# A change to a kernel

A Trainium2 kernel in raw Bass. Each change is traced through the code before it is run; then its result is given, and at the end why.

## The inputs

The reference program's inputs, by name, type and shape:

~~~text
x: float32 [8, 256, 512]
ctx_2048: float32 [8, 256, 512]
L0_xattn_Wi: float32 [1536, 16]
L0_xattn_bi: float32 [16]
L0_xattn_Wf: float32 [1536, 16]
L0_xattn_bf: float32 [16]
L0_xattn_ln_scale: float32 [512]
L0_ffn_w_gate: float32 [2048, 512]
L0_ffn_w_up: float32 [2048, 512]
L0_ffn_w_down: float32 [512, 2048]
~~~

## The kernel

This version passes the check below. Parts that the changes do not touch are left out, as marked.

~~~python
import concourse.bass as bass
from concourse import mybir
from contextlib import ExitStack
F32 = mybir.dt.float32
BF16 = mybir.dt.bfloat16
I32 = mybir.dt.int32
FP8 = mybir.dt.float8e4
ALU = mybir.AluOpType
ACT = mybir.ActivationFunctionType
AX = mybir.AxisListType
P = 128
B, S, E = 8, 256, 512
NH, DH = 16, 32
HC = E // P
HPC = P // DH
NCH = S // P
# ... lines 17 to 19 left out
MXB = 32
VW = DH + 1
SPLIT = 3
DROW = 32
GK = 2 * NH
UN = 1024
# ... lines 26 to 29 left out
NEG = -1e30
D_MAX = 1e18
EXPO = 0x7F800000
W_UNIT = 2.0 ** -4
INV_W = float(252 << 23)
W_SLOPE = 2.0 ** 22 * 0.8125
W_BASE = 2.0 ** 23 * 0.5625 * W_UNIT
W_LOW = -6.0 * W_UNIT
W_HIGH = (2.0 ** 23 * 2.1875 + 6.0) * W_UNIT
INV_A = float((254 - 4) << 23)
ACT_MAX = 7.5 * 2.0 ** -6
W_OUT = 1.0 / (4.0 * W_UNIT)
A_OUT = 16.0
PW = 1024
# ... lines 44 to 50 stand in the diff
    def at(self, step, k):
        return step * self.per + k + 1
    def two_back(self, step, k):
        first = isinstance(step, int) and step == 0
        return self.at(step, max(k - 1, 0) if first else k - 1)
    def unit(self, w):
        return self.at(w, 1)
    def unit_before(self, w, n):
        return self.at(0, 0) if isinstance(w, int) and w < n else self.at(w, 1 - n)
class Chain:
    def __init__(self, eng, sem, per):
        self.eng, self.sem, self.per = eng, sem, per
        self.base = self.k = self.before = 0
    def link(self, ins):
        self.tag(ins)
        self.wait()
# ... lines 67 to 69 left out
    def wait(self):
        self.eng.wait_ge(self.sem, self.base + self.k)
    def enter(self, rounds):
        if self.k:
            self.before, self.k = self.k, 0
        self.base = rounds * self.per + self.before
    def again(self):
        assert self.k == self.per, self.k
        self.k = 0
    def leave(self, rounds):
        self.base, self.k = self.before + rounds * self.per, 0
def kernel_body(nc, x, ctx_in, wi, bi, wf, bf, ln_scale, w_gate, w_up, w_down,
# ... lines 82 to 91 left out
    with ExitStack() as st:
        def sb(name, shape, dt=F32):
            return st.enter_context(nc.sbuf_tensor(name, shape, dt))
        def sem(name):
            return st.enter_context(nc.semaphore(name))
        def stage(name, per=1):
            stages.append(Stage(sem(name), per))
            return stages[-1]
        x1_dram = nc.dram_tensor("x1_scratch", [TILES, P, E], F32, kind="Internal").ap()
        gs_dram = nc.dram_tensor("gate_split_scratch", [2 * SPLIT, P, S], BF16, kind="Internal").ap()
# ... lines 102 to 116 stand in the diff
        qTa = sb("qTa", [P, B, HC, S])
        kTa = sb("kTa", [P, B, HC, S])
# ... lines 119 to 123 left out
        sq = early_part(0).rearrange("p c (h d) -> p c h d", d=DH)
# ... lines 125 to 133 left out
        gT = sb("gT", [P, NCH + 1, P])
        movt = sb("movt", [P, HPC, HC * P], BF16)
# ... lines 136 to 149 stand in the diff
        ng = CT[1][:, 0:S]
        fc, nms, e2, wj, g5 = mn, ab, ig, f2, ab[:, 0:P]
        spl = hf[:, :, :, :].rearrange("p c h d -> p (c h d)")[:, 0:SPLIT * S].bitcast(BF16) \
            .rearrange("p (s t) -> p s t", t=S)
        sm = sb("sm", [P, 5, NCH, NH])
        st2 = sb("st2", [P, NCH, 6])
        mv2 = sb("mv2", [P, NCH, 2])
        rs2 = sb("rs2", [P, NCH])
# ... lines 158 to 163 left out
        x8 = sb("x8", [P, NCH * E], FP8)
        xc = sb("xc", [P, NCH * E], BF16)
        xd = xc
        wraw = [sb(f"wraw{u}", [P, UN]) for u in range(2)]
        wy = [sb(f"wy{u}", [P, UN]) for u in range(2)]
        wm = [sb(f"wm{u}", [P, UN]) for u in range(2)]
        wq = [sb(f"wq{u}", [P, UN], BF16) for u in range(2)]
        wam = [sb(f"wam{u}", [P, UB]) for u in range(2)]
        ws4 = [sb(f"ws4{u}", [P, UB]) for u in range(2)]
        winv = [sb(f"winv{u}", [P, UB]) for u in range(2)]
        pam = sb("pam", [P, PB])
# ... lines 175 to 189 left out
        psA = st.enter_context(nc.psum_tensor("psA", [P, HPC, 512], F32))
        psB = [st.enter_context(nc.psum_tensor(f"psB{i}", [P, 512], F32)) for i in range(2)]
        psC = [st.enter_context(nc.psum_tensor(f"psC{i}", [P, 512], F32)) for i in range(2)]
# ... lines 193 to 202 left out
        dve_ffn_step = sem("dve_ffn_step")
# ... lines 204 to 209 stand in the diff
        mv_ready = stage("mv_ready")
# ... lines 211 to 234 left out
        wT_ev = stage("wT_ev")
# ... lines 236 to 242 left out
        qs_ready = stage("qs_ready")
# ... lines 244 to 249 left out
        h_done = stage("h_done", 8)
        inter_done = stage("inter_done")
# ... lines 252 to 257 stand in the diff
        x1_st = sem("x1_st")
# ... lines 259 to 264 left out
        xqT_ev = stage("xqT_ev")
# ... lines 266 to 282 left out
        def spread(ap, n, width=MXB):
            return ap.unsqueeze(2).broadcast_to([P, n, width])
        def settle(eng):
            eng.sem_inc(waits_carried, 1)
        def pipeline(chain, eng, step):
            step(0, 0, 0, True, False)
            with eng.Fori(0, B // 2 - 1) as i:
                for q in range(2):
                    if chain and q == 0:
                        chain.enter(i)
                    step(2 * i + q + 1, 1 - q, i + q, False, False)
                if chain:
# ... lines 295 to 300 stand in the diff
        @block.sync
        def _(sp):
# ... lines 303 to 317 left out
            for k in range(2):
                sp.dma_start(wgt[:, :, NH * k:NH * (k + 1)], (wi_v, wf_v)[k]).then_inc(const_ld, 16)
# ... lines 320 to 435 left out
        def _(gp):
# ... lines 437 to 439 left out
            nc.gpsimd.affine_select(out=ident[:, :], in_=ident[:, :], compare_op=ALU.not_equal, fill=1.0,
                                    base=0, pattern=[[-1, P]], channel_multiplier=1).then_inc(pool_init, 1)
            gp.wait_ge(pool_init, 2)
            nc.gpsimd.tensor_copy(identb[:, :], ident[:, :]).then_inc(pool_init, 1)
            ch = Chain(gp, pool_pre_step, 2 * POOL_PRE)
# ... lines 445 to 450 left out
            def x_rsqrt(b):
                gp.wait_ge(mv_ready.sem, mv_ready.at(b, 1))
                gp.wait_ge(qn_ready.sem, qn_ready.at(b, 0))
                rsqrt(ch, rs1[:, :], mv[:, :, 1], rt1[:, :], mv[:, :, 0], nm1[:, :],
                      nb1[:, :]).then_inc(rs_ready.sem, 1)
            def scale_w(w, p):
                gp.wait_ge(inv_ready.sem, inv_ready.unit(w))
                gp.wait_ge(wn_ready.sem, wn_ready.unit_before(w, 2))
                settle(gp)
                nc.gpsimd.tensor_tensor(blocks(wy[p][:, :]), blocks(wraw[p][:, :]), spread(winv[p][:, :], UB),
# ... lines 461 to 468 stand in the diff
                    for s in range(SPLIT):
                        if done:
                            gp.wait_ge(hot_step, done)
                        nc.gpsimd.affine_select(out=hot[:, :], in_=hot[:, :], compare_op=ALU.not_equal, fill=1.0,
                                                base=-(DROW * slot + SPLIT + HC * s), pattern=[[-1, HC]],
                                                channel_multiplier=1).then_inc(hot_step, 1)
                        done += 1
                nc.gpsimd.tensor_tensor(cen[:, :], cen[:, :], ident[:, :], ALU.add).then_inc(pool_init, 1)
            def gate_weights():
                gp.wait_ge(const_ld, 16 * 5)
# ... lines 479 to 487 stand in the diff
            pipeline(ch, gp, pre_step)
            scale_w(B, 0)
# ... lines 490 to 499 stand in the diff
                ch.link(nc.gpsimd.tensor_tensor(hn, hn, lns[:, :].unsqueeze(1).broadcast_to([P, NCH, E]), ALU.mult))
# ... lines 501 to 504 left out
                nc.gpsimd.tensor_tensor(x1, hn, xr, ALU.add).then_inc(x1_ready.sem, 1)
# ... lines 506 to 510 left out
            def weigh(b, p):
                gp.wait_ge(gT_ev, 1)
                gp.wait_ge(vp_ready.sem, vp_ready.at(b, 1))
                gp.wait_ge(state_mm.sem, state_mm.at(b, 0))
                settle(gp)
                nc.gpsimd.tensor_tensor(vw[:, :, :].rearrange("p (i j) d -> p i j d", j=HPC),
# ... lines 517 to 547 stand in the diff
                gp.wait_ge(pT_mm.sem, pT_mm.two_back(t, h))
                settle(gp)
                nc.gpsimd.tensor_tensor(blocks(pd[h]), blocks(pc[h]),
                                        spread(ps4[h][:, :], PB), ALU.mult).then_inc(pq_ready.sem, 1)
            def add_x1(t, p, n):
# ... lines 553 to 556 left out
                nc.gpsimd.tensor_tensor(yo[p], x1r[p], ya[p], ALU.add).then_inc(y_out.sem, 1)
# ... lines 558 to 573 left out
        def _(act):
            act.preload_act_table_set("natural_log_exp_and_others")
            def x_norm(b, p):
                act.wait_ge(rs_ready.sem, rs_ready.at(b, 1))
                for c in range(NCH):
                    last = nc.scalar.activation(xt[p][:, c, :], xt[p][:, c, :], ACT.Identity, scale=rs1[:, c:c + 1],
                                                bias=nb1[:, c:c + 1])
                last.then_inc(qn_ready.sem, 1)
            def copy_T(b, k):
                act.wait_ge(tr_done.sem, tr_done.at(b, k + 1))
                for c in range(NCH):
                    last = nc.scalar.activation((qTa, kTa)[k][:, b, :, c * P:(c + 1) * P],
                                                psA[:, 2 * k + c, :].rearrange("p (i t) -> p i t", i=HC), ACT.Copy)
                last.then_inc(tr_ev.sem, 1)
            def round_const(w, p):
                act.wait_ge(pow_ready.sem, pow_ready.unit(w))
                nc.scalar.activation(wm[p][:, :], wm[p][:, :], ACT.Identity, scale=W_SLOPE,
                                     bias=wbase[:, 0:1]).then_inc(m_ready.sem, 1)
            def evac_gate_up(w, which, b):
                act.wait_ge(wT_mm.sem, wT_mm.unit(w))
                nc.scalar.activation((WgT, WuT)[which][:, :, bass.ts(b, 2 * P)],
                                     psC[1][:, :].bitcast(BF16).rearrange("p (c t) -> p c t", c=HC),
                                     ACT.Copy).then_inc(wT_ev.sem, 1)
            def evac_down(w, b):
                act.wait_ge(wT_mm.sem, wT_mm.unit(w))
# ... lines 599 to 608 stand in the diff
            act.wait_ge(dve_init, 1)
            x_norm(0, 0)
# ... lines 611 to 626 left out
            nc.scalar.activation(ab, ab, ACT.Ln, bias=ones[:, 0:1]).then_inc(ls_ready, 1)
            def copy_v(b, p, c):
                act.wait_ge(v_mm.sem, v_mm.at(b, c + 1))
                if c == 0:
                    act.wait_ge(h_done.sem, h_done.at(b - 1, 0) if not isinstance(b, int) or b else h_done.at(0, 0))
                nc.scalar.activation(vp[p][:, c, :, 0:DH], psC[0][:, :].rearrange("p (h d) -> p h d", d=DH),
                                     ACT.Copy).then_inc(vp_ready.sem, 1)
# ... lines 634 to 637 left out
            nc.scalar.activation(e2, nms, ACT.Exp).then_inc(gexp_ready, 1)
            act.wait_ge(split_ready, 1)
            nc.scalar.activation(wj[:, 0:P], ga[:, 0:P], ACT.Exp, bias=ng[:, P - 1:P]).then_inc(gexp_ready, 1)
            act.wait_ge(gexp_ready, 1)
            nc.scalar.activation(g5, ng[:, P:S], ACT.Exp, bias=gmx[:, P - 1:P]).then_inc(g5_ready, 1)
# ... lines 643 to 652 stand in the diff
                act.wait_ge(d_mm.sem, d_mm.at(b, n + 1))
                nc.scalar.activation(Dt[n % 2][:, :], psB[n % 2][:, :], ACT.Exp).then_inc(d_exp.sem, 1)
            def copy_h(b, c):
                act.wait_ge(hn_ready.sem, hn_ready.at(b, 0))
                if c == 0:
                    act.wait_ge(h_done.sem, h_done.at(b, HPC))
                else:
                    act.wait_ge(inter_done.sem, inter_done.at(b, 1))
                nc.scalar.activation(hf[:, c, :, :].rearrange("p (i j) d -> p j i d", j=HPC),
                                     psA[:, :, 0:HC * VW].rearrange("p j (i d) -> p j i d", d=VW),
                                     ACT.Copy).then_inc(h_ev.sem, 1)
            def square(b):
                act.wait_ge(h_ev.sem, h_ev.at(b, 2))
                act.wait_ge(x1_ready.sem, x1_ready.at(b, 0))
                nc.scalar.activation(sq, hf[:, :, :, 0:DH], ACT.Square).then_inc(sq_ready.sem, 1)
            def x1_norm(b):
                act.wait_ge(rs2_ready.sem, rs2_ready.at(b, 1))
                act.wait_ge(xc_ready.sem, xc_ready.at(b, 0))
                for c in range(NCH):
                    last = nc.scalar.activation(xn[:, c, :], x1[:, c, :], ACT.Identity, scale=rs2[:, c:c + 1],
                                                bias=nb2[:, c:c + 1])
                last.then_inc(xn_ready.sem, 1)
            def evac_xq(b):
# ... lines 676 to 713 stand in the diff
                nc.scalar.activation(sg, psA[:, 0:PC, :].rearrange("p a b -> p (a b)"), ACT.Silu,
                                     scale=W_OUT * A_OUT).then_inc(silu_done.sem, 1)
            def pT_copy(t, h):
                act.wait_ge(down_done.sem, down_done.two_back(t, h))
                act.wait_ge(pT_mm.sem, pT_mm.at(t, h + 1))
                nc.scalar.activation(pTs[h], psB[h][:, :].bitcast(BF16), ACT.Copy).then_inc(pT_ev.sem, 1)
            def y_copy(t, p):
                act.wait_ge(down_done.sem, down_done.at(t, 2))
                act.wait_ge(y_out.sem, y_out.at(t, 0))
                nc.scalar.activation(ya[p], psC[p][:, :], ACT.Copy,
                                     scale=(W_OUT * A_OUT) ** 2).then_inc(y_ev.sem, 1)
            def tile(t, p):
                for h in range(2):
# ... lines 727 to 735 stand in the diff
            evac_xq(B - 1)
            with act.Fori(0, TILES // 2 - 1) as i:
# ... lines 738 to 740 left out
                pT_copy(TILES - 1, h)
# ... lines 742 to 750 stand in the diff
            ve.wait_ge(dve_gate_step, 2)
            for j in range(HPC):
# ... lines 753 to 758 left out
            ch = Chain(ve, dve_pre_step, 2 * DVE_PRE)
# ... lines 760 to 765 left out
            def w_front(w, p, n):
                ve.wait_ge(w_ld[p], 16 * n + 16)
                ch.link(reduce_blocks(blocks(wraw[p][:, :]), wam[p][:, :]))
                ch.link(power(wam[p][:, :], ws4[p][:, :]))
                inverse(ws4[p][:, :], winv[p][:, :], INV_W).then_inc(inv_ready.sem, 1)
            def w_pow(w, p):
                ve.wait_ge(y_ready.sem, y_ready.unit(w))
                nc.vector.tensor_scalar(wm[p][:, :].bitcast(I32), wy[p][:, :].bitcast(I32), EXPO, None,
                                        ALU.bitwise_and).then_inc(pow_ready.sem, 1)
            def w_round(w, p):
                ve.wait_ge(m_ready.sem, m_ready.unit(w))
                ch.link(nc.vector.scalar_tensor_tensor(out=wy[p][:, :], in0=wy[p][:, :], scalar=W_LOW, in1=wm[p][:, :],
                                                       op0=ALU.max, op1=ALU.add))
                ve.wait_ge(wT_mm.sem, wT_mm.unit_before(w, 2))
                nc.vector.scalar_tensor_tensor(out=wq[p][:, :], in0=wy[p][:, :], scalar=W_HIGH, in1=wm[p][:, :],
                                               op0=ALU.min, op1=ALU.subtract).then_inc(wn_ready.sem, 1)
            def w_back(w, p):
                ve.wait_ge(wn_ready.sem, wn_ready.unit(w))
                nc.vector.tensor_tensor(blocks(wq[p][:, :]), blocks(wq[p][:, :]), spread(ws4[p][:, :], UB),
# ... lines 785 to 790 stand in the diff
                ve.wait_ge(st_ready.sem, st_ready.at(b, 1))
                ve.wait_ge(rs_ready.sem, rs_ready.at(b, 0))
                settle(ve)
                for c in range(NCH):
# ... lines 795 to 806 stand in the diff
            pipeline(ch, ve, pre_step)
            ch = Chain(ve, dve_gate_step, 0)
# ... lines 809 to 814 left out
            ve.wait_ge(hot_step, 2 * NCH * SPLIT)
            nc.vector.tensor_copy(movt[:, :, :].rearrange("p j (i t) -> p j i t", t=P),
                                  hot[:, :].unsqueeze(1).unsqueeze(3).broadcast_to([P, HPC, HC, P])).then_inc(tables_ready, 1)
# ... lines 818 to 824 stand in the diff
            ch.link(nc.vector.tensor_scalar(ng, gmx, -1.0, None, ALU.mult))
            nc.vector.tensor_tensor(nms, ng, fc, ALU.subtract).then_inc(decay_ready, 1)
# ... lines 827 to 832 left out
            ch.wait()
# ... lines 834 to 837 left out
            w_pow(B + 1, 1)
# ... lines 839 to 847 stand in the diff
                ve.wait_ge(h_ev.sem, h_ev.at(b, 2))
                ch.tag(nc.vector.scalar_tensor_tensor(out=sm[:, 0], in0=n, scalar=-1.0, in1=n, op0=ALU.mult, op1=ALU.max))
                ve.wait_ge(sq_ready.sem, sq_ready.at(b, 1))
                ch.wait()
# ... lines 852 to 855 left out
                nc.vector.scalar_tensor_tensor(out=sm[:, 0], in0=sm[:, 1], scalar=EPS, in1=sm[:, 1],
                                               op0=ALU.mult, op1=ALU.mult)
                ch.link(nc.vector.reduce_sum(sm[:, 2], sq, AX.X))
                nc.vector.scalar_tensor_tensor(out=sm[:, 3], in0=sm[:, 2], scalar=1.0 / DH, in1=sm[:, 0],
                                               op0=ALU.mult, op1=ALU.add).then_inc(hv_ready.sem, 1)
            def head_norm(b):
# ... lines 862 to 868 stand in the diff
                for c in range(NCH):
# ... lines 870 to 875 left out
            def x1_round(b):
                flat = xn.rearrange("p c e -> p (c e)")
                ve.wait_ge(xn_ready.sem, xn_ready.at(b, 1))
                ch.link(reduce_blocks(blocks(flat), xam[:, :]))
                ve.wait_ge(xq_ready.sem, xq_ready.at(b, 0))
# ... lines 881 to 885 left out
                ve.wait_ge(xqT_mm.sem, xqT_mm.at(b, 0))
                settle(ve)
# ... lines 888 to 921 stand in the diff
            head_var(B - 1)
            head_norm(B - 1)
            fch = Chain(ve, dve_ffn_step, 2 * FFN_LINKS)
            def pair(t, h):
                ve.wait_ge(silu_done.sem, silu_done.at(t, h + 1))
                ve.wait_ge(up_done.sem, up_done.at(t, h + 1))
                nc.vector.tensor_tensor(pr, sg, psA[:, PC:2 * PC, :].rearrange("p a b -> p (a b)"),
                                        ALU.mult).then_inc(p_ready.sem, 1)
                ve.wait_ge(p_ready.sem, p_ready.at(t, h + 1))
                fch.link(reduce_blocks(blocks(pr), pam[:, :]))
                ve.wait_ge(pq_ready.sem, pq_ready.two_back(t, h))
                fch.link(power(pam[:, :], ps4[h][:, :]))
                inverse(ps4[h][:, :], pinv[:, :], INV_A).then_inc(s4_ready.sem, 1)
                ve.wait_ge(s4_ready.sem, s4_ready.at(t, h + 1))
# ... lines 936 to 955 left out
        def _(pe):
# ... lines 957 to 992 left out
            def w_transpose(w, p, order):
                pe.wait_ge(wT_ev.sem, wT_ev.unit_before(w, 1))
                pe.wait_ge(wq_ready.sem, wq_ready.unit(w))
                dst = psC[1][:, :].bitcast(BF16)
                for s, d in order:
                    last = nc.tensor.transpose(dst[:, d * P:(d + 1) * P], wq[p][:, s * P:(s + 1) * P], identb[:, :])
                last.then_inc(wT_mm.sem, 1)
            rows_order = [(t * HC + c, c * 2 + t) for c in range(HC) for t in range(2)]
# ... lines 1001 to 1028 left out
            def state(b):
                pe.wait_ge(ctc_ld, 16 * b + 16)
                pe.wait_ge(vp_ready.sem, vp_ready.at(b, 2))
                pe.wait_ge(vw_ready.sem, vw_ready.at(b, 1))
                for h in range(NH):
                    i4, j = divmod(h, HPC)
                    last = nc.tensor.matmul(psC[0][DH * j:DH * (j + 1), i4 * VW:(i4 + 1) * VW],
                                            ctc[:, DH * h:DH * (h + 1)], vw[:, h, :], start=True, stop=True)
                last.then_inc(state_mm.sem, 1)
            def qk(b, c):
                pe.wait_ge(h_ev.sem, h_ev.at(b, c))
                settle(pe)
                for i4 in range(HC):
                    for j in range(HPC):
                        r = slice(DH * j, DH * (j + 1))
                        last = nc.tensor.matmul(psA[:, j, i4 * P:(i4 + 1) * P], kTa[r, b, i4, c * P:(c + 1) * P],
                                                qTa[r, b, i4, c * P:(c + 1) * P], start=True, stop=True)
                        if i4 == HC - 1:
                            last.then_inc(qk_done.sem, 1)
            def decay(b, p, n):
                c, j = divmod(n, HPC)
                if n == 0:
                    pe.wait_ge(d_ld, 16 * NCH * (1 + SPLIT) * b + 16 * NCH * (1 + SPLIT))
# ... lines 1052 to 1058 stand in the diff
            def heads(b, p, n):
                c, j = divmod(n, HPC)
                if j == 0:
# ... lines 1062 to 1077 stand in the diff
                pe.wait_ge(xq_ready.sem, xq_ready.at(b, 1))
                dst = psC[1][:, :].bitcast(BF16)
                for k in range(NCH * HC):
# ... lines 1081 to 1119 stand in the diff
            pe.wait_ge(gexp_ready, 2)
            for k in range(NCH + 1):
                src = e2[:, k * P:(k + 1) * P] if k < NCH else wj[:, 0:P]
# ... lines 1123 to 1134 stand in the diff
                pe.wait_ge(silu_done.sem, silu_done.at(t, h))
                for a in range(PC):
# ... lines 1137 to 1164 left out
            def tile(t, b, q):
                for h in range(2):
                    p_transpose(t - 1, h)
                    gate(t, b, q, h)
                    up(t, b, q, h)
# ... lines 1170 to 1179 stand in the diff
            with pe.Fori(0, TILES // 2 - 1) as i:
                for p in range(2):
# ... lines 1182 to 1205 left out
~~~

## The check

Each version is built for the chip and then run in the instruction-level simulator with its race detector on. The run must end, and the outputs must be finite and agree with the reference within bounds. A version can fail by a data race, a semaphore race, a deadlock, NaN or inf, wrong values, a read of memory that it has not written, or a refusal by the build. The simulator fills memory that was never written with NaN and refuses most reads of bytes that still belong to an earlier tile.

## Change 1, to the kernel above

~~~diff
--- before.py
+++ after.py
@@ -44,7 +44,7 @@
 PC = PW // E
 PK = PW // P
 PB = PW // MXB
-DVE_PRE, DVE_LINKS, FFN_LINKS, POOL_PRE, POOL_LINKS = 3, 15, 6, 2, 3
+DVE_PRE, DVE_LINKS, FFN_LINKS, POOL_PRE, POOL_LINKS = 3, 15, 6, 2, 6
 class Stage:
     def __init__(self, sem, per):
         self.sem, self.per = sem, per
@@ -102,15 +102,13 @@
         g5_dram = nc.dram_tensor("gate_carry_scratch", [P, P], F32, kind="Internal").ap()
         ident = sb("ident", [P, P])
         identb = sb("identb", [P, P], BF16)
-        mask = sb("mask", [P, HC, P], BF16)
+        mask = sb("mask", [P, P], BF16)
         hot = sb("hot", [P, HC], BF16)
-        wgt = sb("wgt", [P, 3 * HC, GK])
         brow = sb("brow", [1, GK])
         cen = sb("cen", [P, P])
         lns = sb("lns", [P, E])
-        mhalf = sb("mhalf", [P, NCH * NH])
+        mhalf = sb("mhalf", [P, NCH])
         wbase = sb("wbase", [P, 1])
-        ones = sb("ones", [P, S])
         WgT = sb("WgT", [P, HC, INNER], BF16)
         WuT = sb("WuT", [P, HC, INNER], BF16)
         WdT = sb("WdT", [P, IC, E], BF16)
@@ -136,14 +134,16 @@
         statt = sb("statt", [P, HPC, P], BF16)
         g5b = sb("g5b", [P, HC, P])
         ctc = sb("ctc", [P, E])
-        qs = sb("qs", [P, HC, P])
-        Sst = sb("Sst", [P, HC, VW])
+        qs = [sb(f"qs{p}", [P, HC, P]) for p in range(2)]
+        Sst = [sb(f"Sst{p}", [P, HC, VW]) for p in range(2)]
         vp = [sb(f"vp{p}", [P, NCH, NH, VW]) for p in range(2)]
         vw = sb("vw", [P, NH, VW])
         Dt = [sb(f"Dt{n}", [P, HC * P]) for n in range(2)]
-        CT = [sb(f"CT{n}", [P, HC * P]) for n in range(2)]
+        CT = [sb(f"CT{n}", [P, HC * P]) for n in range(HPC)]
         hf = sb("hf", [P, NCH, NH, VW])
-        gn = qs[:, :, :].rearrange("p (a c) t -> p a c t", a=2)
+        wgt = vw[:, :, :].rearrange("p h d -> p (h d)")[:, 0:3 * HC * GK].rearrange("p (c k) -> p c k", k=GK)
+        ones = qs[0][:, 0:NCH, :].rearrange("p a t -> p (a t)")
+        gn = qs[1][:, :, :].rearrange("p (a c) t -> p a c t", a=2)
         ig, ab = (Dt[0][:, k * S:(k + 1) * S] for k in range(2))
         mn, f2 = (Dt[1][:, k * S:(k + 1) * S] for k in range(2))
         ga, gmx = (CT[0][:, k * S:(k + 1) * S] for k in range(2))
@@ -204,6 +204,7 @@
         pool_pre_step = sem("pool_pre_step")
         pool_step = sem("pool_step")
         act_gate_step = sem("act_gate_step")
+        act_step = sem("act_step")
         x_ld = [sem(f"x_ld{p}") for p in range(2)]
         c_ld = [sem(f"c_ld{p}") for p in range(2)]
         st_ready = stage("st_ready")
@@ -252,6 +253,7 @@
         h_ev = stage("h_ev", 2)
         sq_ready = stage("sq_ready")
         hv_ready = stage("hv_ready")
+        he_ready = stage("he_ready")
         hr_ready = stage("hr_ready")
         hn_ready = stage("hn_ready")
         x1_ready = stage("x1_ready")
@@ -295,6 +297,20 @@
                     chain.again()
             if chain:
                 chain.leave(B // 2 - 1)
+            step(B - 1, 1, B // 2 - 1, False, True)
+        def pipeline2(chain, eng, step):
+            step(0, 0, 0, True, False)
+            step(1, 1, 0, False, False)
+            with eng.Fori(0, B // 2 - 2) as i:
+                for q in range(2):
+                    if chain and q == 0:
+                        chain.enter(i)
+                    step(2 * i + q + 2, q, i + 1, False, False)
+                if chain:
+                    chain.again()
+            if chain:
+                chain.leave(B // 2 - 2)
+            step(B - 2, 0, B // 2 - 1, False, False)
             step(B - 1, 1, B // 2 - 1, False, True)
         def after(p, n):
             return 1 - p, n + p
@@ -461,8 +477,8 @@
                                         ALU.mult).then_inc(y_ready.sem, 1)
             def tables():
                 gp.wait_ge(dve_init, 1)
-                nc.gpsimd.affine_select(out=mask[:, :, :], in_=mask[:, :, :], compare_op=ALU.is_ge, fill=NEG,
-                                        base=0, pattern=[[0, HC], [1, P]],
+                nc.gpsimd.affine_select(out=mask[:, :], in_=mask[:, :], compare_op=ALU.is_ge, fill=NEG,
+                                        base=0, pattern=[[1, P]],
                                         channel_multiplier=-1).then_inc(tables_ready, 1)
                 done = 0
                 for slot in range(2 * NCH):
@@ -479,9 +495,9 @@
                 nc.gpsimd.tensor_tensor(wgt[:, HC:2 * HC, :], wgt[:, HC:2 * HC, :], wgt[:, 2 * HC:3 * HC, :],
                                         ALU.add).then_inc(wgt_ready, 1)
             def pre_step(b, p, n, first, last):
+                if not last:
+                    x_rsqrt(b + 1)
                 scale_w(b, p)
-                if not last:
-                    x_rsqrt(b + 1)
             x_rsqrt(0)
             tables()
             gate_weights()
@@ -490,10 +506,13 @@
             scale_w(B + 1, 1)
             ch = Chain(gp, pool_step, 2 * POOL_LINKS)
             def head_rsqrt(b):
-                gp.wait_ge(hv_ready.sem, hv_ready.at(b, 1))
-                nc.gpsimd.tensor_tensor(sm[:, 4, :, :].rearrange("p c h -> p (c h)"),
-                                        sm[:, 3, :, :].rearrange("p c h -> p (c h)"), mhalf[:, :],
-                                        ALU.pow).then_inc(hr_ready.sem, 1)
+                var, guess, half, root = (sm[:, k] for k in (3, 4, 2, 0))
+                gp.wait_ge(he_ready.sem, he_ready.at(b, 1))
+                ch.link(nc.gpsimd.tensor_tensor(half, guess, guess, ALU.mult))
+                ch.link(nc.gpsimd.tensor_tensor(half, half, var, ALU.mult))
+                settle(gp)
+                ch.link(nc.gpsimd.tensor_scalar(half, half, -0.5, 1.5, ALU.mult, ALU.add))
+                nc.gpsimd.tensor_tensor(root, guess, half, ALU.mult).then_inc(hr_ready.sem, 1)
             def residual(b):
                 hn = sq.rearrange("p c h d -> p c (h d)")
                 gp.wait_ge(hn_ready.sem, hn_ready.at(b, 1))
@@ -517,31 +536,35 @@
                                         vp[p][:, 0, :, :].rearrange("p (i j) d -> p i j d", j=HPC),
                                         gT[:, NCH, bass.ts(b, NH)].rearrange("p (j i) -> p i j", i=HC).unsqueeze(3)
                                         .broadcast_to([P, HC, HPC, VW]), ALU.mult).then_inc(vw_ready.sem, 1)
-            def carry_q(b):
+            def carry_q(b, p):
                 gp.wait_ge(g5b_ld, 16 * HPC * b + 16 * HPC)
-                gp.wait_ge(inter_done.sem, inter_done.at(b, 0))
+                if not (isinstance(b, int) and b < 2):
+                    gp.wait_ge(inter_done.sem, inter_done.at(b, -1))
                 settle(gp)
-                nc.gpsimd.tensor_tensor(qs[:, :, :], qTa[:, b, :, P:S], g5b[:, :, :], ALU.mult).then_inc(qs_ready.sem, 1)
+                nc.gpsimd.tensor_tensor(qs[p][:, :, :], qTa[:, b, :, P:S], g5b[:, :, :], ALU.mult).then_inc(qs_ready.sem, 1)
             def back_x(b):
                 gp.wait_ge(xc_ready.sem, xc_ready.at(b, 1))
                 settle(gp)
                 nc.gpsimd.tensor_tensor(blocks(xd[:, :]), blocks(xc[:, :]), spread(xs4[:, :], XB),
                                         ALU.mult).then_inc(xq_ready.sem, 1)
             def step(b, p, n, first, last):
+                if not first:
+                    head_rsqrt(b - 1)
                 if not last:
                     scale_w(2 * b + B + 2, 0)
                 if not first:
-                    head_rsqrt(b - 1)
                     residual(b - 1)
+                if not last:
+                    weigh(b + 1, 1 - p)
+                    carry_q(b + 1, 1 - p)
+                if not first:
                     x1_rsqrt(b - 1)
                 if not last:
                     scale_w(2 * b + B + 3, 1)
-                    weigh(b + 1, 1 - p)
-                    carry_q(b + 1)
                 if not first:
                     back_x(b - 1)
             weigh(0, 0)
-            carry_q(0)
+            carry_q(0, 0)
             pipeline(ch, gp, step)
             def back_p(t, h):
                 gp.wait_ge(q_ready.sem, q_ready.at(t, h + 1))
@@ -599,10 +622,10 @@
                 nc.scalar.activation(WdT[:, bass.ts(b, 2), :].rearrange("p a b -> p (a b)"), psC[1][:, :].bitcast(BF16),
                                      ACT.Copy).then_inc(wT_ev.sem, 1)
             def pre_step(b, p, n, first, last):
+                if not last:
+                    x_norm(b + 1, 1 - p)
                 copy_T(b, 0)
                 copy_T(b, 1)
-                if not last:
-                    x_norm(b + 1, 1 - p)
                 round_const(b, p)
                 if not first:
                     evac_down(b - 1, b - 1)
@@ -643,10 +666,16 @@
             act.wait_ge(gT_mm, 1)
             nc.scalar.activation(gT[:, :, :].rearrange("p a t -> p (a t)"), psB[1][:, 0:(NCH + 1) * P],
                                  ACT.Copy).then_inc(gT_ev, 1)
-            def copy_state(b):
-                act.wait_ge(inter_done.sem, inter_done.at(b, 0))
+            ch = Chain(act, act_step, 2)
+            def head_power(b):
+                act.wait_ge(hv_ready.sem, hv_ready.at(b, 1))
+                ch.link(nc.scalar.activation(sm[:, 4], sm[:, 3], ACT.Ln))
+                nc.scalar.activation(sm[:, 4], sm[:, 4], ACT.Exp, scale=-0.5).then_inc(he_ready.sem, 1)
+            def copy_state(b, p):
+                if not (isinstance(b, int) and b < 2):
+                    act.wait_ge(inter_done.sem, inter_done.at(b, -1))
                 act.wait_ge(state_mm.sem, state_mm.at(b, 1))
-                nc.scalar.activation(Sst[:, :, :].rearrange("p i d -> p (i d)"), psC[0][:, 0:HC * VW],
+                nc.scalar.activation(Sst[p][:, :, :].rearrange("p i d -> p (i d)"), psC[0][:, 0:HC * VW],
                                      ACT.Copy, scale=float(DH) ** -0.5).then_inc(state_ev.sem, 1)
             def exps(b, n):
                 act.wait_ge(c_ready.sem, c_ready.at(b, max(n - 1, 0)))
@@ -676,38 +705,39 @@
                 act.wait_ge(xqT_mm.sem, xqT_mm.at(b, 1))
                 nc.scalar.activation(spent_b[:, b, 0:NCH * E], psC[1][:, :].bitcast(BF16), ACT.Copy).then_inc(xqT_ev.sem, 1)
             def step(b, p, n, first, last):
-                if not first:
-                    square(b - 1)
                 exps(b, 0)
                 exps(b, 1)
-                if not last:
-                    copy_v(b + 1, 1 - p, 0)
                 exps(b, 2)
                 exps(b, 3)
-                evac_gate_up(2 * b + B + 1, 1, b)
-                if not last:
-                    round_const(2 * b + B + 2, 0)
                 exps(b, 4)
                 copy_h(b, 0)
-                if not first:
-                    x1_norm(b - 1)
                 exps(b, 5)
+                if not first:
+                    head_power(b - 1)
+                if not last:
+                    copy_v(b + 1, 1 - p, 0)
+                evac_gate_up(2 * b + B, 0, b)
+                if not first and not (isinstance(b, int) and b == 1):
+                    evac_xq(b - 2)
                 if not last:
                     copy_v(b + 1, 1 - p, 1)
                 exps(b, 6)
-                if not last:
-                    evac_gate_up(2 * b + B + 2, 0, b + 1)
                 exps(b, 7)
                 if not last:
-                    copy_state(b + 1)
+                    round_const(2 * b + B + 2, 0)
+                copy_h(b, 1)
+                if not first:
+                    x1_norm(b - 1)
+                square(b)
+                if not last:
+                    copy_state(b + 1, 1 - p)
+                evac_gate_up(2 * b + B + 1, 1, b)
+                if not last:
                     round_const(2 * b + B + 3, 1)
-                copy_h(b, 1)
-                if not first:
-                    evac_xq(b - 1)
+            copy_state(0, 0)
             round_const(B + 1, 1)
-            copy_state(0)
-            evac_gate_up(B, 0, 0)
-            pipeline(None, act, step)
+            pipeline2(ch, act, step)
+            head_power(B - 1)
             def silu(t, h):
                 act.wait_ge(p_ready.sem, p_ready.at(t, h))
                 act.wait_ge(gate_done.sem, gate_done.at(t, h + 1))
@@ -727,9 +757,9 @@
                     pT_copy(t - 1, h)
                     silu(t, h)
                 y_copy(t - 1, p)
-            square(B - 1)
             act.preload_act_table_set("silu_and_others")
             silu(0, 0)
+            evac_xq(B - 2)
             silu(0, 1)
             x1_norm(B - 1)
             tile(1, 0)
@@ -742,9 +772,9 @@
             y_copy(TILES - 1, 1)
         @block.vector
         def _(ve):
-            nc.vector.memset(mask[:, :, :], 0.0)
+            nc.vector.memset(mask[:, :], 0.0)
             nc.vector.memset(hot[:, :], 0.0)
-            nc.vector.memset(ones[:, :], 1.0)
+            nc.vector.memset(ones, 1.0)
             nc.vector.memset(wbase[:, :], W_BASE)
             nc.vector.memset(cen[:, :], 0.0).then_inc(dve_gate_step, 1)
             nc.vector.memset(statt[:, :, :], 0.0).then_inc(dve_gate_step, 1)
@@ -785,6 +815,7 @@
                                         ALU.mult).then_inc(wq_ready.sem, 1)
             def x_stats(b, p, n):
                 ve.wait_ge(x_ld[p], 16 * n + 16)
+                ve.wait_ge(mv_ready.sem, mv_ready.at(b, 0))
                 for c in range(NCH):
                     last = nc.vector.bn_stats(stt[:, c, :], xt[p][:, c, :])
                 last.then_inc(st_ready.sem, 1)
@@ -795,12 +826,11 @@
                     last = nc.vector.bn_aggr(mv[:, c, :], stt[:, c, :])
                 last.then_inc(mv_ready.sem, 1)
             def pre_step(b, p, n, first, last):
+                if not last:
+                    x_stats(b + 1, *after(p, n))
                 w_front(b, p, n)
                 if not first:
                     w_round(b - 1, 1 - p)
-                if not last:
-                    x_stats(b + 1, *after(p, n))
-                if not first:
                     w_back(b - 1, 1 - p)
                 w_pow(b, p)
             x_stats(0, 0, 0)
@@ -818,7 +848,7 @@
             ve.wait_ge(ls_ready, 1)
             ch.link(nc.vector.scalar_tensor_tensor(out=f2[:, :], in0=mn[:, :], scalar=-1.0, in1=ab[:, :],
                                                    op0=ALU.mult, op1=ALU.subtract))
-            ch.link(nc.vector.tensor_tensor_scan(fc, ones[:, :], f2, 0.0, ALU.mult, ALU.add))
+            ch.link(nc.vector.tensor_tensor_scan(fc, ones, f2, 0.0, ALU.mult, ALU.add))
             ch.link(nc.vector.tensor_tensor(ga, ig, fc, ALU.subtract))
             ch.link(nc.vector.tensor_tensor_scan(gmx, ga, ga, -3e38, ALU.max, ALU.max))
             nc.vector.tensor_scalar(spl[:, 0, :], gmx, -1.0, None, ALU.mult)
@@ -839,9 +869,9 @@
             ch = Chain(ve, dve_step, 2 * DVE_LINKS)
             def c_mult(b, n):
                 ve.wait_ge(qk_done.sem, qk_done.at(b, n + 1))
-                ve.wait_ge(h_done.sem, h_done.at(b, max(n - 1, 0)))
+                ve.wait_ge(h_done.sem, h_done.at(b, max(n - HPC + 1, 0)))
                 ve.wait_ge(d_exp.sem, d_exp.at(b, n + 1))
-                nc.vector.scalar_tensor_tensor(out=CT[n % 2][:, :], in0=psA[:, n % HPC, :], scalar=float(DH) ** -0.5,
+                nc.vector.scalar_tensor_tensor(out=CT[n % HPC][:, :], in0=psA[:, n % HPC, :], scalar=float(DH) ** -0.5,
                                                in1=Dt[n % 2][:, :], op0=ALU.mult, op1=ALU.mult).then_inc(c_ready.sem, 1)
             def head_var(b):
                 n = hf[:, :, :, DH]
@@ -862,7 +892,7 @@
                 ve.wait_ge(hr_ready.sem, hr_ready.at(b, 1))
                 nc.vector.tensor_tensor(sq.rearrange("p c h d -> p (c h) d"),
                                         hf[:, :, :, 0:DH].rearrange("p c h d -> p (c h) d"),
-                                        spread(sm[:, 4].rearrange("p c h -> p (c h)"), NCH * NH),
+                                        spread(sm[:, 0].rearrange("p c h -> p (c h)"), NCH * NH),
                                         ALU.mult).then_inc(hn_ready.sem, 1)
             def x1_stats(b):
                 ve.wait_ge(x1_ready.sem, x1_ready.at(b, 1))
@@ -888,34 +918,28 @@
                 nc.vector.tensor_scalar(xc[:, :], x8[:, :], ACT_MAX, -ACT_MAX, ALU.min,
                                         ALU.max).then_inc(xc_ready.sem, 1)
             def step(b, p, n, first, last):
+                for k in range(HPC):
+                    c_mult(b, k)
+                if not first:
+                    head_var(b - 1)
                 if not last:
                     w_front(2 * b + B + 2, 0, b + B // 2 + 1)
-                if not first:
-                    head_var(b - 1)
-                c_mult(b, 0)
-                c_mult(b, 1)
                 w_round(2 * b + B + 1, 1)
-                c_mult(b, 2)
                 if not first:
                     head_norm(b - 1)
                 w_back(2 * b + B + 1, 1)
-                c_mult(b, 3)
+                for k in range(HPC, 2 * HPC):
+                    c_mult(b, k)
                 if not last:
                     w_pow(2 * b + B + 2, 0)
                 if not first:
                     x1_stats(b - 1)
-                c_mult(b, 4)
                 if not last:
                     w_front(2 * b + B + 3, 1, b + B // 2 + 1)
-                c_mult(b, 5)
-                if not last:
                     w_round(2 * b + B + 2, 0)
+                    w_back(2 * b + B + 2, 0)
                 if not first:
                     x1_round(b - 1)
-                c_mult(b, 6)
-                if not last:
-                    w_back(2 * b + B + 2, 0)
-                c_mult(b, 7)
                 if not last:
                     w_pow(2 * b + B + 3, 1)
             pipeline(ch, ve, step)
@@ -1052,7 +1076,7 @@
                 if not (isinstance(b, int) and b == 0 and n < 2):
                     pe.wait_ge(d_exp.sem, d_exp.at(b, n - 1))
                 r = slice(DROW * (2 * p + c), DROW * (2 * p + c + 1))
-                nc.tensor.matmul(psB[n % 2][:, :], identb[:, :], mask[:, :, :].rearrange("p i t -> p (i t)"),
+                nc.tensor.matmul(psB[n % 2][:, :].rearrange("p (i t) -> p i t", i=HC), identb[:, :], mask[:, :].unsqueeze(1).broadcast_to([P, HC, P]),
                                  start=True, stop=False, skip_group_check=True)
                 nc.tensor.matmul(psB[n % 2][:, :], statt[r, j, :], movt[r, j, :], start=False, stop=True,
                                  skip_group_check=True).then_inc(d_mm.sem, 1)
@@ -1062,16 +1086,16 @@
                     pe.wait_ge(vp_ready.sem, vp_ready.at(b, c + 1))
                 pe.wait_ge(c_ready.sem, c_ready.at(b, n + 1))
                 for i4 in range(HC):
-                    last = nc.tensor.matmul(psA[:, j, i4 * VW:(i4 + 1) * VW], CT[n % 2][:, i4 * P:(i4 + 1) * P],
+                    last = nc.tensor.matmul(psA[:, j, i4 * VW:(i4 + 1) * VW], CT[n % HPC][:, i4 * P:(i4 + 1) * P],
                                             vp[p][:, c, HPC * i4 + j, :], start=i4 == 0, stop=c == 0, skip_group_check=True)
                 last.then_inc(h_done.sem, 1)
-            def inter(b):
+            def inter(b, p):
                 pe.wait_ge(state_ev.sem, state_ev.at(b, 1))
                 pe.wait_ge(qs_ready.sem, qs_ready.at(b, 1))
                 for i4 in range(HC):
                     for j in range(HPC):
                         r = slice(DH * j, DH * (j + 1))
-                        last = nc.tensor.matmul(psA[:, j, i4 * VW:(i4 + 1) * VW], qs[r, i4, :], Sst[r, i4, :],
+                        last = nc.tensor.matmul(psA[:, j, i4 * VW:(i4 + 1) * VW], qs[p][r, i4, :], Sst[p][r, i4, :],
                                                 start=False, stop=True, skip_group_check=True)
                 last.then_inc(inter_done.sem, 1)
             def x_transpose(b):
@@ -1081,39 +1105,34 @@
                     last = nc.tensor.transpose(dst[:, k * P:(k + 1) * P], xd[:, k * P:(k + 1) * P], identb[:, :])
                 last.then_inc(xqT_mm.sem, 1)
             def step(b, p, n, first, last):
-                qk(b, 0)
-                heads(b, p, 0)
-                decay(b, p, 2)
+                for k in range(HPC):
+                    heads(b, p, k)
+                    decay(b, p, k + 2)
                 if not last:
                     centre(b + 1, 0)
-                heads(b, p, 1)
-                decay(b, p, 3)
-                heads(b, p, 2)
-                decay(b, p, 4)
-                if not first:
-                    pe.wait_ge(xqT_ev.sem, xqT_ev.at(b - 1, 0))
-                w_transpose(2 * b + B + 1, 1, rows_order)
-                heads(b, p, 3)
-                decay(b, p, 5)
                 qk(b, 1)
+                w_transpose(2 * b + B, 0, rows_order)
+                if b >= 2:
+                    pe.wait_ge(wT_ev.sem, wT_ev.unit(2 * b + B))
+                    x_transpose(b - 2)
                 if not last:
                     centre(b + 1, 1)
                 heads(b, p, 4)
                 decay(b, p, 6)
                 heads(b, p, 5)
                 decay(b, p, 7)
-                if not last:
-                    w_transpose(2 * b + B + 2, 0, rows_order)
-                    state(b + 1)
                 heads(b, p, 6)
                 heads(b, p, 7)
-                inter(b)
-                if not first:
-                    pe.wait_ge(wT_ev.sem, wT_ev.unit(2 * b + B + (1 if last else 2)))
-                    x_transpose(b - 1)
+                inter(b, p)
+                if not last:
+                    state(b + 1)
+                if b >= 2:
+                    pe.wait_ge(xqT_ev.sem, xqT_ev.at(b - 2, 1))
+                w_transpose(2 * b + B + 1, 1, rows_order)
                 if not last:
                     decay(b + 1, 1 - p, 0)
                     decay(b + 1, 1 - p, 1)
+                    qk(b + 1, 0)
             pe.wait_ge(pool_init, 4)
             centre(0, 0)
             centre(0, 1)
@@ -1123,12 +1142,12 @@
                 last = nc.tensor.transpose(psB[1][:, k * P:(k + 1) * P], src, ident[:, :])
             last.then_inc(gT_mm, 1)
             state(0)
-            w_transpose(B, 0, rows_order)
             pe.wait_ge(tables_ready, 2)
             pe.wait_ge(ls_ready, 1)
             decay(0, 0, 0)
             pe.wait_ge(gT_ev, 1)
             decay(0, 0, 1)
+            qk(0, 0)
             for b in range(B):
                 step(b, b % 2, b // 2, b == 0, b == B - 1)
             def gate(t, b, q, h):
@@ -1170,10 +1189,12 @@
                     down(t - 1, 1 - q, h)
             pe.wait_ge(h_ev.sem, h_ev.at(B - 1, 2))
             pe.wait_ge(wT_ev.sem, wT_ev.unit(3 * B - 1))
-            pe.wait_ge(xqT_ev.sem, xqT_ev.at(B - 2, 1))
             for h in range(2):
                 gate(0, 0, 0, h)
                 up(0, 0, 0, h)
+                if h == 0:
+                    x_transpose(B - 2)
+                    pe.wait_ge(xqT_ev.sem, xqT_ev.at(B - 2, 1))
             tile(1, 0, 1)
             x_transpose(B - 1)
             pe.wait_ge(xqT_ev.sem, xqT_ev.at(B - 1, 1))
~~~

### Trace

1. The hunks in order.
- `POOL_LINKS` goes from 3 to 6.
- `mask` becomes [P, P] and `mhalf` [P, NCH]. The own buffers of `wgt` and `ones` go.
- `qs` and `Sst` become pairs and `CT` becomes four. `wgt` becomes a view of `vw`, `ones` of `qs[0]`, `gn` of `qs[1]`.
- New semaphore `act_step` and new stage `he_ready`.
- `pipeline2` peels steps 0, 1, B-2 and B-1.
- Pool: `affine_select` on the small mask. `pre_step` is reordered. `head_rsqrt` becomes a Newton step on `sm` 4, 3, 2, 0. `carry_q` takes p. `step` is reordered.
- Activation: `pre_step` is reordered. `head_power` is new. `copy_state` takes p. `step` is rewritten. The start of the tail changes.
- Vector: memsets on the new shapes. `x_stats` gains a wait. `pre_step` is reordered. `c_mult` uses `CT[n % HPC]`, `head_norm` reads `sm[:, 0]`, `step` is reordered.
- PE: the mask operand is broadcast, `heads` reads four `CT`, `inter` takes p. `step` is reordered, `qk(b + 1, 0)` moves to its end, and `x_transpose` runs two steps late.

2. Semaphore convention. `at(step, k)` is `step * per + k + 1`. `x_rsqrt(0)` waits for `mv_ready.at(0, 1)` = 2, while `x_stats(0, 0, 0)` adds 1. In the passing kernel each stage must therefore start at 1; the lines that do so are left out. So `at(b, 0)` means b completions for a stage with per 1, `at(b, 1)` means b+1, and `at(b, -1)` means b-1.

3. Aliases. `wgt` needs 3·4·32 = 384 floats and `vw` has 16·33 = 528. Its first new writer is `weigh(0, 0)`, behind `gp.wait_ge(gT_ev, 1)`. That comes after the gate values exist, so the gate weights are spent. `ones` covers 2·128 = 256 floats, which is S. The memset writes it under the new name. `carry_q(0, 0)` overwrites it after `g5b_ld` reaches 64, and that data derives from the scan that read `ones`. `gn` in `qs[1]` is next written by `carry_q(1, 1)` in step 0, later still. These close.

4. Space per partition. Removed: mask 768, wgt 1536, mhalf 120, ones 1024, in all 3448 bytes. Added: qs 2048, Sst 528, CT 4096, in all 6672. Net growth is 3224 bytes. The total cannot be formed because allocations are left out.

5. The `CT` ring. `c_mult(b, 4)` writes `CT[0]`, last read by `heads(b, 0)`. Its wait is `h_done.at(b, 1)`, one head done. `c_mult(b, 7)` waits for four heads and overwrites what `heads(b, 3)` read. `c_mult(b, 0)` waits for `at(b, 0)`, all 8b earlier heads. This closes.

6. The `qs` and `Sst` pairs. `carry_q(2, 0)` waits for `inter_done.at(2, -1)` = 2, so `inter(0)` is done, the last reader of `qs[0]`. For b = 7 the value is 7, so `inter(5)` is done. `copy_state` has the same wait. This closes.

7. Chain counts. The Pool step now links 3 in `head_rsqrt` and 1 in `residual`. `x1_rsqrt` is left out, but the old constant 3 less the one of `residual` leaves it 2. The sum is 6, as declared. On Activation, step 1 makes one link. `enter(i)` gives base 2i + 1, and the two links of a round wait for 2i + 2 and 2i + 3. `again` sees k = 2. After two rounds `leave(2)` gives base 5, and step 6 waits for 6. This closes.

8. Pre-phase order. Vector does `x_stats(b + 1)` first, Pool does `x_rsqrt(b + 1)` and Activation does `x_norm(b + 1)`. `x_rsqrt(b + 1)` needs `qn_ready.at(b + 1, 0)`, which is `x_norm(b)` from the previous step. `w_round(b - 1)` needs `round_const(b - 1)`, also of the previous step. Among the printed waits there is no cycle. The sync loads are left out.

9. The new head normalisation. Who feeds `head_norm(b - 1)`? It opens with `ve.wait_ge(hr_ready.sem, hr_ready.at(b, 1))`. `hr_ready` is incremented by `head_rsqrt`, which now opens with `gp.wait_ge(he_ready.sem, he_ready.at(b, 1))`. `he_ready` is incremented only by `head_power`, on Activation. The old `head_rsqrt` needed only `hv_ready`, so Activation was not in this path after `square`. The arithmetic g·(1.5 - 0.5·g²·v) is a correct Newton step, and `sm[:, 0]` is free once `hv_ready` has fired.

10. Where does Activation run `head_power(b - 1)`? The new order is `exps(b, 0)` to `exps(b, 4)`, `copy_h(b, 0)`, `exps(b, 5)`, then `head_power(b - 1)`. `copy_h` begins with `act.wait_ge(hn_ready.sem, hn_ready.at(b, 0))`, because it overwrites `hf`, which `head_norm(b - 1)` reads.

11. Step 0 by hand. `copy_h(0, 0)` waits for `hn_ready` ≥ 1, met by the starting value. `first` is True, so `head_power` is not issued. `copy_h(0, 1)` waits for `inter_done.at(0, 1)` = 2, and `inter(0, 0)` comes before any PE wait on that copy. `square(0)` follows with `x1_ready.at(0, 0)` = 1. Nothing in step 0 creates `he_ready` = 2.

12. Step 1 by hand. Vector issues `c_mult(1, 0)` to `c_mult(1, 3)`, fed by `exps(1, 0)` to `exps(1, 3)`, then `head_var(0)`, which raises `hv_ready` to 2. It reaches `head_norm(0)` and waits for `hr_ready` ≥ 2. Pool step 1 starts with `head_rsqrt(0)` and waits for `he_ready` ≥ 2. Activation passes at most `exps(1, 4)` and stands at `copy_h(1, 0)`, waiting for `hn_ready.at(1, 0)` = 2. The only increment is in `head_norm(0)`.

13. Can anything break the ring? `head_power(0)` is placed only in step 1, after that `copy_h`; the call after `pipeline2` is for B-1. The Trainium skill's PSUM page gives ScalarE and VectorE strict FIFO queues, so `head_power` cannot pass the blocked copy. The cycle is `copy_h(1, 0)` → `head_norm(0)` → `head_rsqrt(0)` → `head_power(0)` → behind `copy_h(1, 0)`. It holds on every schedule.

14. Remaining places, briefly. `qk(b + 1, 0)` waits for `h_ev.at(b + 1, 0)`, both copies of step b, so `psA` is free. `qk(b, 1)` waits for one copy. In step 0, `w_transpose(B, 0)` waits for `wT_ev.unit_before(w, 1)` and `wq_ready`, and Activation's `evac_gate_up(2 * b + B, 0, b)` answers it. For `psC[1]`, `x_transpose(b - 2)` follows the wait for `wT_ev.unit(2 * b + B)`, and the next `w_transpose` waits for `xqT_ev.at(b - 2, 1)`. The mask broadcast yields 4·128 = 512 columns, one bank. No race stands out before step 1.

15. Weighing. The certain fault is the wait cycle at step 1 among Activation, Vector and Pool. A refusal for space is only possible, since growth is about 3 KiB and the total is unknown. No printed line shows an earlier race. The forecast is that the run stops in a deadlock, with Activation at `copy_h(1, 0)`, Vector at `head_norm(0)` and Pool at `head_rsqrt(0)`.

Verdict before the run: it deadlocks (chance of passing: 3 in 100).

### Result

The version deadlocked.

~~~text
DeadlockException: Deadlock detected!
simulate(): machine quiescent with 8 timeline(s) still parked — deadlock:
  Core 0: PL waits for ACT, ACT waits for DVE, DVE waits for PL.
  The program has branches, so an instruction said to be still to come may never run.
  Core 0: PL is stuck at I-783 (TensorTensor, kernel.py:511): he_ready (Sem166) is 1 and must be >= 2. ACT I-1370 (Activation, kernel.py:673) would add 1, but comes 5 instructions after I-1362, where ACT is stuck; 5 more instructions would add to it.
  Core 0: ACT is stuck at I-1362 (EventSemaphore, just before kernel.py:690): hn_ready (Sem168) is 1 and must be >= 2. DVE I-2229 (TensorTensor, kernel.py:893) would add 1, but DVE is stuck at it; 3 more instructions would add to it.
  Core 0: DVE is stuck at I-2229 (TensorTensor, kernel.py:893): hr_ready (Sem167) is 1 and must be >= 2. PL I-798 (TensorTensor, kernel.py:515) would add 1, but comes 7 instructions after I-783, where PL is stuck; 3 more instructions would add to it.
  Core 0: SP is stuck at I-346 (EventSemaphore, just before kernel.py:330): y_ready (Sem140) is 13 and must be >= 14. PL I-810 (TensorTensor, kernel.py:476) would add 1, but comes 11 instructions after I-783, where PL is stuck; 3 more instructions would add to it.
  Core 0: PE is stuck at I-3453 (EventSemaphore, just before kernel.py:1068): h_ev (Sem163) is 3 and must be >= 4. ACT I-1363 (Activation, kernel.py:690) would add 1, but comes 1 instruction after I-1362, where ACT is stuck; 9 more 
~~~

## Trying a fix

Steps 12 and 13 found this ring. PL lacks `he_ready` 2 from the `head_power` Activation at line 673, ACT lacks `hn_ready` 2 at `copy_h(1, 0)`, and DVE lacks `hr_ready` 2 at line 893. `head_power(b - 1)` must precede `copy_h(b, 0)`.

~~~diff
--- before.py
+++ after.py
@@ -711,8 +711,8 @@
                 exps(b, 3)
                 exps(b, 4)
+                if not first:
+                    head_power(b - 1)
                 copy_h(b, 0)
                 exps(b, 5)
-                if not first:
-                    head_power(b - 1)
                 if not last:
                     copy_v(b + 1, 1 - p, 0)
~~~

`head_power(b - 1)` needs `head_var(b - 1)`, which follows only `c_mult(b, 3)`, fed by `exps(b, 3)`; `square(b - 1)` was issued a step earlier. `head_norm` can then release `copy_h(b, 0)`. The link counts of `act_step` stay the same. The later steps show no cycle in the printed waits. The risk is a race or order fault in left-out sync lines or aliases, first reached now. The build already accepted the space. Chance of passing: 76 in 100.

The patched version passed the check.

The patched version passed, so no later deadlock or race showed in the simulator; it was not run on a chip. The patch cures the ring and keeps the change: `copy_h(b, 0)` already needed `head_norm(b - 1)`. "follows only `c_mult(b, 3)`" is too narrow: `head_var` also waits for `h_ev` and `sq_ready`, all met by step b - 1.

## Why change 1 failed

An engine's queue adds an order that no semaphore shows: work behind a wait cannot feed that wait. The Trainium skill's PSUM page gives strict FIFO queues for ScalarE and VectorE. The passing kernel has the same `hn_ready` wait, but there `head_rsqrt` needed only `hv_ready`, and `square(b - 1)` stood first in the step, so nothing behind `copy_h` fed `head_norm`.

On a chip. It would hang too (not run): the waits are in the program, and the queues are strict FIFO there.

The trace in hindsight. The forecast was right. Step 13 decided it; steps 10 and 12 supply the order and the value 2, and the message reports the same three waits. Step 2 infers the starting value 1 from left-out lines, which the reported values of 1 support. Step 7 infers the two links of `x1_rsqrt` from the old constant, and step 8 leaves the sync loads open. The space doubt of step 4 is settled, since the failing version built and ran. That run stopped in step 1 and did not test the later rounds of steps 5 to 7. The patched version ran through them and passed, with the rings and the link counts unchanged.

To carry over. When a change puts a new stage on an engine inside a path that used to bypass it, check that the engine reaches that stage before any of its own waits that need the stage's result, directly or through other engines. If a buffer-reuse wait stands in front, reorder the stage or give the buffer a second copy and wait one use further back.
